# A change to a kernel

A Trainium2 kernel in Tile. Each change is traced through the code before it is run; then its result is given, and at the end why.

## The inputs

The reference program's inputs, by name, type and shape:

~~~text
x: float32 [8, 256, 256]
ctx_1024: float32 [8, 256, 256]
L0_attn_Wq: float32 [6, 256, 256]
L0_attn_bq: float32 [6, 256]
L0_attn_Wk: float32 [6, 256, 256]
L0_attn_bk: float32 [6, 256]
L0_attn_Wv: float32 [6, 256, 256]
L0_attn_bv: float32 [6, 256]
L0_attn_Wo: float32 [6, 256, 256]
L0_attn_bo: float32 [6, 256]
L0_attn_g1: float32 [6, 256]
L0_attn_be1: float32 [6, 256]
L0_attn_W1: float32 [6, 256, 1024]
L0_attn_b1: float32 [6, 1024]
L0_attn_W2: float32 [6, 1024, 256]
L0_attn_b2: float32 [6, 256]
L0_attn_g2: float32 [6, 256]
L0_attn_be2: float32 [6, 256]
L0_attn_gf: float32 [256]
L0_attn_bf: float32 [256]
L0_xattn_wq1: float32 [16, 16, 16]
L0_xattn_wk1: float32 [16, 16, 16]
L0_xattn_wq2: float32 [16, 16, 16]
L0_xattn_wk2: float32 [16, 16, 16]
L0_xattn_wv: float32 [16, 16, 16]
L0_xattn_wo: float32 [256, 256]
L0_xattn_gain: float32 []
L0_ffn_cn_w1: float32 [256, 256]
L0_ffn_cn_b1: float32 [256]
L0_ffn_cn_w2: float32 [256, 128]
L0_ffn_cn_b2: float32 [128]
L0_ffn_cn_w3: float32 [128, 64]
L0_ffn_cn_b3: float32 [64]
L0_ffn_cn_w4: float32 [64, 1]
L0_ffn_cn_b4: float32 [1]
L0_ffn_gc_w1: float32 [256, 128]
L0_ffn_gc_b1: float32 [128]
L0_ffn_gc_w2: float32 [128, 64]
L0_ffn_gc_b2: float32 [64]
L0_ffn_gc_w3: float32 [64, 1]
L0_ffn_gc_b3: float32 [1]
L0_ffn_adaptive_range: float32 [1]
~~~

## The kernel

This version passes the check below.

~~~python
import heapq
from contextlib import ExitStack
import concourse.bass as bass
import concourse.tile as tile
from concourse import mybir
from concourse.masks import make_identity
from concourse._compat import with_exitstack
F32 = mybir.dt.float32
F32R = mybir.dt.float32r
I32 = mybir.dt.int32
AF = mybir.ActivationFunctionType
ALU = mybir.AluOpType
AX = mybir.AxisListType
PSUM = bass.MemoryType.PSUM
DRAM = bass.MemoryType.DRAM
NB = 8
NLAY = 6
P = 128
GROUPS = ((0, 1, 2, 3), (4, 5, 6, 7))
T_Q = (0.0, 0.8)
T_S = (1.1, 0.9)
T_W = (2.3, 0.3)
T_F = (2.7, 1.0)
T_U = (0.8, 1.0)
T_FF = 1.0
def run_tasks(tasks):
    heap = [(t0, n, t0, ln, mk, None) for n, (t0, ln, mk) in enumerate(tasks)]
    heapq.heapify(heap)
    while heap:
        t, n, t0, ln, mk, g = heapq.heappop(heap)
        if g is None:
            g = mk()
            if g is None:
                continue
        try:
            f = next(g)
        except StopIteration:
            continue
        heapq.heappush(heap, (t0 + ln * f, n, t0, ln, mk, g))
@with_exitstack
def decoder_kernel(ctx: ExitStack, tc: tile.TileContext, A, out, nlay=NLAY, groups=GROUPS):
    nc = tc.nc
    pe, act, dve, pool, sp = nc.tensor, nc.scalar, nc.vector, nc.gpsimd, nc.sync
    cpool = ctx.enter_context(tc.tile_pool(name="const", bufs=1))
    sbp = ctx.enter_context(tc.tile_pool(name="sb", bufs=1))
    psp = ctx.enter_context(tc.tile_pool(name="ps", bufs=1, space=PSUM))
    drp = ctx.enter_context(tc.tile_pool(name="dr", bufs=1, space=DRAM))
    def C(name, shape, dt=F32):
        return cpool.tile(list(shape), dt, name=name)
    def S(tag, shape, dt=F32, bufs=1):
        return sbp.tile(list(shape), dt, tag=tag, name=tag, bufs=bufs)
    def T2(tag, bufs, dt=F32):
        return S(tag, [P, 2, 256], dt, bufs)
    PSB = {"q": 2, "f": 2, "a": 2, "av": 1, "u": 1}
    def PS(tag="q"):
        return psp.tile([P, 2, 256], F32, tag=tag, name="p_" + tag, bufs=PSB[tag])
    def mm3(o, w, x, start=True, stop=True):
        n = 3 * len(w)
        i = 0
        for (wh, wl), (xh, xl) in zip(w, x):
            for l, r in ((wh, xh), (wh, xl), (wl, xh)):
                pe.matmul(o, lhsT=l, rhs=r, start=start and i == 0, stop=stop and i == n - 1)
                i += 1
    def half(t):
        return slice(t * P, (t + 1) * P)
    xr = [C(f"xr{b}", [P, 2, 256]) for b in range(NB)]
    x_in = A["x"].rearrange("b (t p) d -> b p t d", p=P)
    out_v = out.rearrange("b (t p) d -> b p t d", p=P)
    sp.dma_start(out=xr[groups[0][0]], in_=x_in[groups[0][0]])
    ident = C("ident", [P, P])
    make_identity(nc, ident)
    maskT = C("maskT", [P, P])
    pool.memset(maskT, 1.0)
    pool.affine_select(maskT, maskT, [[-1, P]], ALU.is_ge, 0.0, base=0, channel_multiplier=1)
    maskT = maskT.unsqueeze(1).to_broadcast([P, 2, P])
    onesr = C("onesr", [P, P], F32R)
    pool.memset(onesr.bitcast(F32), 1.0)
    npass = nlay * len(groups)
    W = {}
    raws = {}
    def wload(kind, w, j=0):
        if w >= npass:
            return
        l = w % nlay
        r = T2("wraw", 2)
        if kind == "o":
            v = A["L0_attn_Wo"][l].rearrange("(g q c m) n -> q c m g n", q=2, c=2, m=16)
            for q in range(2):
                for c in range(2):
                    sp.dma_start(out=r[c * 64:(c + 1) * 64, q, :], in_=v[q, c])
        elif kind in "qkv":
            sp.dma_start(out=r, in_=A["L0_attn_W" + kind][l].rearrange("(k p) n -> p k n", p=P))
        elif kind == "1":
            sp.dma_start(out=r, in_=A["L0_attn_W1"][l].rearrange("(k p) (j n) -> j p k n", p=P, n=256)[j])
        else:
            sp.dma_start(out=r, in_=A["L0_attn_W2"][l].rearrange("(j k p) n -> j p k n", p=P, k=2)[j])
        raws[kind, w, j] = r
    def wprep(kind, w, j=0):
        if w >= npass:
            return
        r = raws.pop((kind, w, j))
        tag = {"1": "w1", "2": "w2"}.get(kind, "wa")
        h = T2(tag + "h", 4, F32R)
        lo = T2(tag + "l", 4, F32R)
        if kind in "qk":
            rv = r.rearrange("p k (m h d) -> p (k m) d h", m=2, h=8)
            hv = h.rearrange("p k (m d h) -> p (k m) d h", m=2, h=8)
            lv = lo.rearrange("p k (m d h) -> p (k m) d h", m=2, h=8)
        else:
            rv, hv, lv = r, h, lo
        dve.tensor_copy(hv, rv)
        pool.tensor_tensor(lv, rv, hv, ALU.subtract)
        W[kind, w, j] = (h, lo)
    bqk = C("bqk", [P, 2, NLAY, 2])
    nbqk = C("nbqk", [P, 2, NLAY, 2])
    bqk1 = C("bqk1", [P, 2, NLAY, 2])
    bcol = C("bcol", [P, 72])
    rowd = drp.tile([3, NLAY, 2, 256], F32, name="rowd")
    def prep_biases():
        qkraw = T2("hf", 3).rearrange("p a b -> p (a b)")[0:24, 0:P]
        sp.dma_start(out=qkraw[0:12], in_=A["L0_attn_bq"].rearrange("l (c p) -> (l c) p", p=P))
        sp.dma_start(out=qkraw[12:24], in_=A["L0_attn_bk"].rearrange("l (c p) -> (l c) p", p=P))
        qkp = T2("hf", 3).rearrange("p a b -> p (a b)")[0:24, 0:P]
        dve.tensor_copy(qkp.rearrange("r (d h) -> r d h", h=8), qkraw.rearrange("r (h d) -> r d h", h=8))
        pt = PS()
        pe.transpose(pt[:, 0, 0:24], qkp, ident[0:24, 0:24])
        dve.tensor_copy(bqk.rearrange("p a l c -> p (a l c)"), pt[:, 0, 0:24])
        dve.tensor_scalar(nbqk, bqk, -1.0, None, ALU.mult)
        dve.tensor_scalar(bqk1, bqk, 1.0, None, ALU.add)
        craw = T2("hf", 3).rearrange("p a b -> p (a b)")[0:72, 0:P]
        sp.dma_start(out=craw[0:48], in_=A["L0_attn_b1"].rearrange("l (c p) -> (l c) p", p=P))
        sp.dma_start(out=craw[48:60], in_=A["L0_attn_be1"].rearrange("l (c p) -> (l c) p", p=P))
        sp.dma_start(out=craw[60:72], in_=A["L0_attn_be2"].rearrange("l (c p) -> (l c) p", p=P))
        pt = PS()
        pe.transpose(pt[:, 0, 0:72], craw, ident[0:72, 0:72])
        dve.tensor_copy(bcol, pt[:, 0, 0:72])
        ra = T2("hf", 3)[0:18, 0, :]
        rb = T2("hf", 3)[0:18, 0, :]
        pool.memset(rb, 0.0)
        sp.dma_start(out=ra[0:6], in_=A["L0_attn_bv"])
        sp.dma_start(out=ra[6:12], in_=A["L0_attn_bo"])
        sp.dma_start(out=ra[12:18], in_=A["L0_attn_b2"])
        sp.dma_start(out=rb[7:12], in_=A["L0_attn_be2"][0:5])
        sp.dma_start(out=rb[12:18], in_=A["L0_attn_be1"])
        dve.tensor_tensor(ra, ra, rb, ALU.add)
        rh = T2("fh", 2, F32R)[0:18, 0, :]
        rl = T2("fl", 2, F32R)[0:18, 0, :]
        dve.tensor_copy(rh, ra)
        dve.tensor_tensor(rl, ra, rh, ALU.subtract)
        for i, t in enumerate((rh, rl)):
            sp.dma_start(out=rowd.rearrange("s l i n -> i (s l) n")[i], in_=t.bitcast(F32))
    rows, gb = {}, {}
    def rload(w):
        if w >= npass:
            return
        l = w % nlay
        t = S("rows", [66, 256], F32R, bufs=2)
        for s in range(3):
            sp.dma_start(out=t.bitcast(F32)[32 * s:32 * s + 2], in_=rowd[s, l])
        rows[w] = t
        for which in "12":
            t = S("gb" + which, [P, 256], bufs=2)
            sp.dma_start(out=t, in_=A["L0_attn_g" + which][l].unsqueeze(0).to_broadcast([P, 256]))
            gb[which, w] = t.unsqueeze(1).to_broadcast([P, 2, 256])
    def b1col(l, f):
        return bcol[:, l * 8 + f:l * 8 + f + 1]
    def be1col(l, c):
        return bcol[:, 48 + l * 2 + c:49 + l * 2 + c]
    def be2col(l, c):
        return bcol[:, 60 + l * 2 + c:61 + l * 2 + c]
    def rowbias(o, s, w):
        pe.matmul(o, lhsT=onesr[32 * s:32 * s + 2, :], rhs=rows[w][32 * s:32 * s + 2, :], start=False, stop=True)
    def rstd_of(var, n, eps=1e-5):
        v = S("nv", [P, 32], bufs=2)[:, 0:n]
        t = S("nt", [P, 32], bufs=2)[:, 0:n]
        z = S("nz", [P, 32], bufs=3)[:, 0:n]
        dve.tensor_scalar(v, var, eps, None, ALU.add)
        dve.tensor_scalar(t.bitcast(I32), v.bitcast(I32), 1, None, ALU.logical_shift_right)
        dve.tensor_scalar(z.bitcast(I32), t.bitcast(I32), -1, 0x5F3759DF, ALU.mult, ALU.add)
        for _ in range(3):
            dve.tensor_tensor(t, z, z, ALU.mult)
            dve.scalar_tensor_tensor(t, t, -0.5, v, ALU.mult, ALU.mult)
            dve.scalar_tensor_tensor(z, t, 1.5, z, ALU.add, ALU.mult)
        return z
    def normalize(y):
        st = S("bst", [P, 2, 6], bufs=2)
        mv = S("bmv", [P, 2, 2], bufs=2)
        for t in range(2):
            dve.bn_stats(st[:, t, :], y[:, t, :])
        for t in range(2):
            dve.bn_aggr(mv[:, t, :], st[:, t, :])
        z = rstd_of(mv[:, :, 1], 2)
        for t in range(2):
            dve.tensor_scalar(y[:, t, :], y[:, t, :], mv[:, t, 0:1], z[:, t:t + 1], ALU.subtract, ALU.mult)
    def transposed(y, tag="q"):
        pt = PS(tag)
        for t in range(2):
            for c in range(2):
                pe.transpose(pt[:, c, half(t)], y[:, t, half(c)], ident)
        return pt
    def to_T(y, bias, tag="q"):
        pt = transposed(y, tag)
        h = T2("xTh", 2, F32R)
        lo = T2("xTl", 2, F32R)
        if bias is None:
            act.activation(h, pt, AF.Identity)
            dve.tensor_tensor(lo, pt, h, ALU.subtract)
        else:
            for c in range(2):
                act.activation(h[:, c, :], pt[:, c, :], AF.Identity, bias=bias(c))
                dve.scalar_tensor_tensor(lo[:, c, :], pt[:, c, :], bias(c), h[:, c, :], ALU.add, ALU.subtract)
        return h, lo
    st = {}
    stq = [C(f"stq{i}", [P, 8, 256], F32R) for i in range(2)]
    stk = [C(f"stk{i}", [P, 8, 256], F32R) for i in range(2)]
    HB = [(stq[0], stk[0], 0), (stq[0], stk[0], 64), (stq[1], stk[1], 0)]
    HX = [(stq[1], stk[1], 64)]
    vaug = [C(f"vaug{i}", [P, 2, 16, 17]) for i in range(2)]
    for v in vaug:
        pool.memset(v[:, :, :, 16:17], 1.0)
    av_bank = PS("av")
    dve.memset(av_bank, 0.0)
    def stage_q(w, b, k, last):
        l = w % nlay
        tot = 4.4
        done = 0.0
        if l == 0 and k > 0:
            sp.dma_start(out=xr[b], in_=x_in[b])
        xh, xl = to_T(xr[b], None if l == 0 else (lambda c: be2col(l - 1, c)))
        done += 0.25
        yield done / tot
        xs = [(xh[:, c, :], xl[:, c, :]) for c in range(2)]
        hb = [HB[(2 * k + m) % 3] for m in range(2)]
        moves = []
        def move(a, m):
            sk, r0 = hb[m][a], hb[m][2]
            for j in range(3):
                sp.dma_start(out=sk.bitcast(F32)[r0 + 16 * j:r0 + 16 * j + 16], in_=moves[a][j].bitcast(F32)[:, m, :])
        for a, kind in enumerate("qk"):
            wh, wl = W[kind, w, 0]
            ps = PS()
            for m in range(2):
                mm3(ps[:, m, :], [(wh[:, c, half(m)], wl[:, c, half(m)]) for c in range(2)], xs)
                if m == 0:
                    done += 0.65
                    yield done / tot
            e = T2("hf", 3)
            for m in range(2):
                act.activation(e[:, m, :], ps[:, m, :], AF.Relu, scale=-1.0, bias=nbqk[:, a, l, m:m + 1])
            act.activation(e, e, AF.Exp, scale=-1.0)
            for m in range(2):
                dve.scalar_tensor_tensor(e[:, m, :], ps[:, m, :], bqk1[:, a, l, m:m + 1], e[:, m, :], ALU.add, ALU.max)
            h = T2("fh", 2, F32R)
            lo = T2("fl", 2, F32R)
            dve.tensor_copy(h, e)
            pool.tensor_tensor(lo, e, h, ALU.subtract)
            parts = (h, h, lo) if kind == "q" else (lo, h, h)
            moves.append(parts)
            move(a, 0)
            if last:
                wprep(kind, w + 1)
            done += 0.65
            yield done / tot
        wh, wl = W["v", w, 0]
        ps = PS()
        va = vaug[k % 2]
        for t in range(2):
            mm3(ps[:, t, :], [(xh[:, c, half(t)], xl[:, c, half(t)]) for c in range(2)],
                [(wh[:, c, :], wl[:, c, :]) for c in range(2)], stop=False)
            rowbias(ps[:, t, :], 0, w)
            done += 0.75
            if t == 0:
                yield done / tot
        act.copy(va[:, :, :, 0:16], ps.rearrange("p t (h m) -> p t h m", m=16))
        for a in range(2):
            move(a, 1)
        if last:
            wprep("v", w + 1)
        st[b] = dict(hb=hb, v=va)
        yield 1.0
    def stage_s(w, b, k):
        tot = 6.9
        done = 0.0
        d = st[b]
        hb, va = d["hb"], d["v"]
        avs = S("avs", [P, 4, 256])
        pend = []
        o = av_bank
        def av(hg):
            pr = pend[:2]
            del pend[:2]
            for jt in (1, 0):
                for c in range(4):
                    a1, a0 = pr[c // 2]
                    n = 256 if jt else 128
                    pe.matmul(o[32 * c:32 * c + 17, hg % 2, 0:n], lhsT=va[:, jt, 4 * hg + c, :],
                              rhs=(a1 if jt else a0)[:, c % 2, :], start=jt == 1, stop=jt == 0,
                              tile_position=(0, 32 * c))
            if hg % 2 == 1:
                act.copy(avs[:, hg - 1:hg + 1, :], o)
        for pr in range(8):
            p1 = PS("a")
            p0 = PS("a")
            for jt, pp in ((1, p1), (0, p0)):
                for e in range(2):
                    h = 2 * pr + e
                    (tq, tk, r0), s = hb[h // 8], h % 8
                    pe.matmul(pp[:, e, :], lhsT=tk[r0:r0 + 48, s, half(jt)], rhs=tq[r0:r0 + 48, s, :],
                              start=True, stop=True)
            a1 = T2("a1", 3)
            a0 = S("a0", [P, 2, P], bufs=3)
            act.copy(a1, p1)
            pool.affine_select(a1[:, :, P:256], a1[:, :, P:256], [[0, 2], [-1, P]], ALU.is_ge, 0.0, base=0, channel_multiplier=1)
            dve.tensor_tensor(a0, p0[:, :, 0:P], maskT, ALU.mult)
            pend.append((a1, a0))
            done += 0.44
            yield done / tot
            if pr >= 3 and pr % 2 == 1:
                av(pr // 2 - 1)
                done += 0.84
                yield done / tot
        av(3)
        num = T2("num", 1, F32R)
        numf = num.bitcast(F32)
        rb = T2("rb2", 1, F32R)
        rd = S("rd", [P, 32], bufs=2)
        for c in range(4):
            sp.dma_start(out=numf[(c % 2) * 64:(c % 2) * 64 + 64, c // 2, :], in_=avs[32 * c:32 * c + 16])
        sp.dma_start(out=rd, in_=avs[16:128:32])
        dve.tensor_scalar(rd, rd, 1e-6, None, ALU.add)
        dve.reciprocal(rd, rd)
        drt = drp.tile([4, 4, 256], F32, tag="drt", name="drt", bufs=3)
        sp.dma_start(out=drt, in_=rd)
        rbf = rb.bitcast(F32)
        for c in range(4):
            sp.dma_start(out=rbf[(c % 2) * 64:(c % 2) * 64 + 64, c // 2, :], in_=drt[c].unsqueeze(0).to_broadcast([16, 4, 256]))
        of = T2("hf", 3)
        dve.tensor_tensor(of, numf, rbf, ALU.mult)
        dve.tensor_copy(num, of)
        pool.tensor_tensor(rb, of, num, ALU.subtract)
        d["o"] = (num, rb)
        yield 1.0
    def stage_w(w, b, k, last):
        oh, ol = st[b]["o"]
        wh, wl = W["o", w, 0]
        ps = PS()
        for t in range(2):
            mm3(ps[:, t, :], [(oh[:, c, half(t)], ol[:, c, half(t)]) for c in range(2)],
                [(wh[:, c, :], wl[:, c, :]) for c in range(2)], stop=False)
            rowbias(ps[:, t, :], 1, w)
            yield 0.3 + 0.3 * t
        if last:
            wprep("o", w + 1)
        y = xr[b]
        dve.tensor_tensor(y, ps, y, ALU.add)
        normalize(y)
        pool.tensor_tensor(y, y, gb["1", w], ALU.mult)
        yield 1.0
    def stage_f(w, b, k, last):
        l = w % nlay
        tot = 11.0
        done = 0.0
        xh, xl = to_T(xr[b], lambda c: be1col(l, c), "f")
        xs = [(xh[:, c, :], xl[:, c, :]) for c in range(2)]
        done += 0.25
        yield done / tot
        hs = []
        for j in range(4):
            wh, wl = W["1", w, j]
            ps = PS("f")
            for m in range(2):
                mm3(ps[:, m, :], [(wh[:, c, half(m)], wl[:, c, half(m)]) for c in range(2)], xs)
                done += 0.65
                if m == 0:
                    yield done / tot
            hf = T2("hf", 3)
            for m in range(2):
                act.activation(hf[:, m, :], ps[:, m, :], AF.Gelu, bias=b1col(l, 2 * j + m))
            hh = T2("hh", 4, F32R)
            hl = T2("hl", 4, F32R)
            dve.tensor_copy(hh, hf)
            (pool if j % 2 == 0 else dve).tensor_tensor(hl, hf, hh, ALU.subtract)
            hs.append((hh, hl))
            yield done / tot
            if last:
                wprep("1", w + 1, j)
                if j < 2:
                    wload("1", w + 1, j + 2)
                else:
                    wload("2", w + 1, j - 2)
        ps = PS("f")
        for t in range(2):
            for j in range(4):
                wh, wl = W["2", w, j]
                hh, hl = hs[j]
                mm3(ps[:, t, :], [(hh[:, c, half(t)], hl[:, c, half(t)]) for c in range(2)],
                    [(wh[:, c, :], wl[:, c, :]) for c in range(2)], start=j == 0, stop=False)
                done += 0.65
                if last and t == 1:
                    wprep("2", w + 1, j)
                    if j < 2:
                        wload("2", w + 1, j + 2)
                if j < 3:
                    yield done / tot
            rowbias(ps[:, t, :], 2, w)
            yield done / tot
        y = xr[b]
        dve.tensor_tensor(y, ps, y, ALU.add)
        normalize(y)
        pool.tensor_tensor(y, y, gb["2", w], ALU.mult)
        yield 1.0
    XA = {}
    gain = C("gain", [P, 1])
    def prep_xattn():
        sp.dma_start(out=gain, in_=A["L0_xattn_gain"].unsqueeze(0).to_broadcast([P, 1]))
        bdm = S("ocx", [P, 2, 256], bufs=1).rearrange("p a b -> p (a b)")[:, 0:P]
        pool.memset(bdm, 1.0)
        bd3 = bdm.rearrange("p (h d) -> p h d", d=16)
        pool.affine_select(bd3, bd3, [[-16, 8], [0, 16]], ALU.is_ge, 0.0, base=0, channel_multiplier=1)
        pool.affine_select(bd3, bd3, [[16, 8], [0, 16]], ALU.is_ge, 0.0, base=15, channel_multiplier=-1)
        def blocks(mat, c, perm=False):
            raw = S("wxr", [P, 16], bufs=2)
            sp.dma_start(out=raw, in_=A["L0_xattn_" + mat].rearrange("(c h) e d -> c (h e) d", c=2)[c])
            bd = S("wxb", [P, P], bufs=2)
            dve.tensor_tensor(bd.rearrange("p (h d) -> p h d", h=8), raw.unsqueeze(1).to_broadcast([P, 8, 16]), bd3, ALU.mult)
            if not perm:
                return bd
            bp = S("wxb", [P, P], bufs=2)
            dve.tensor_copy(bp.rearrange("p (x d h) -> p x d h", x=2, h=4), bd.rearrange("p (x h d) -> p x d h", x=2, h=4))
            return bp
        mh, ml = C("xmh", [P, 2, 256], F32R), C("xml", [P, 2, 256], F32R)
        pt = PS()
        for mp in range(2):
            for c in range(2):
                pe.matmul(pt[:, mp, half(c)], lhsT=blocks(f"wq{mp + 1}", c), rhs=blocks(f"wk{mp + 1}", c), start=True, stop=True)
        for mp in range(2):
            def pv(a):
                return a[:, mp, :].rearrange("p (ch h d) -> p ch d h", ch=4, h=4)
            def qv(a):
                return a[:, mp, :].rearrange("p (ch d h) -> p ch d h", ch=4, h=4)
            act.copy(qv(mh), pv(pt))
            dve.tensor_tensor(qv(ml), pv(pt), qv(mh), ALU.subtract)
        wv = C("xwv", [P, 2, P])
        pt = PS()
        for c in range(2):
            pe.transpose(pt[:, 0, half(c)], blocks("wv", c, True), ident)
        dve.tensor_copy(wv, pt[:, 0, :].rearrange("p (c n) -> p c n", c=2))
        wo = drp.tile([P, 2, 256], F32, name="xwo")
        raw = T2("hf", 3)
        sp.dma_start(out=raw, in_=A["L0_xattn_wo"].rearrange("(t p) f -> p t f", p=P))
        pt = transposed(raw)
        wt = T2("hf", 3)
        dve.tensor_copy(wt, pt)
        sp.dma_start(out=wo, in_=wt)
        XA.update(mh=mh, ml=ml, wv=wv, wo=wo)
    rowb = {}
    def prep_rows():
        for nm, src in (("be2", A["L0_attn_be2"][nlay - 1]), ("gf", A["L0_attn_gf"]), ("bf", A["L0_attn_bf"])):
            t = C("row_" + nm, [P, 256])
            sp.dma_start(out=t, in_=src.unsqueeze(0).to_broadcast([P, 256]))
            rowb[nm] = t.unsqueeze(1).to_broadcast([P, 2, 256])
    def stage_p(b):
        y = xr[b]
        x0 = T2("hf", 3)
        sp.dma_start(out=x0, in_=x_in[b])
        pool.tensor_tensor(x0, x0, rowb["bf"], ALU.add)
        pool.tensor_tensor(y, y, rowb["be2"], ALU.add)
        normalize(y)
        pool.tensor_tensor(y, y, rowb["gf"], ALU.mult)
        pool.tensor_tensor(y, y, x0, ALU.add)
        yield 0.6
        normalize(y)
        yield 1.0
    xst = {}
    def stage_u(b, c, hh, hx, lean):
        tq, tk, r0 = hx
        ups = ["u"] if lean else ["u", "f", "a", "f", "a", "q"]
        nps = [0]
        def UP():
            nps[0] += 1
            return PS(ups[nps[0] % len(ups)])
        if hh == 0:
            cx = S("cx", [P, 2, P], bufs=1)
            sp.dma_start(out=cx, in_=A["ctx_1024"].rearrange("b (t p) d -> b p t d", p=P)[b, :, :, half(c)])
            cq = S("cq", [P, 2, P], bufs=1)
            dve.tensor_copy(cq.rearrange("p t (x d h) -> p (t x) d h", x=2, h=4), cx.rearrange("p t (x h d) -> p (t x) d h", x=2, h=4))
            pt = UP()
            for t in range(2):
                pe.transpose(pt[:, 0, half(t)], xr[b][:, t, half(c)], ident)
                pe.transpose(pt[:, 1, half(t)], cq[:, t, :], ident)
            xh = T2("xch", 1, F32R)
            xl = T2("xcl", 1, F32R)
            cf = S("cq", [P, 2, P], bufs=1).rearrange("p t n -> p (t n)")
            act.copy(xh, pt)
            dve.tensor_tensor(xl, pt, xh, ALU.subtract)
            act.copy(cf, pt[:, 1, :])
            yield 0.03
            ps = UP()
            for mp in range(2):
                cs = half(c)
                mm3(ps[:, mp, :], [(XA["mh"][:, mp, cs], XA["ml"][:, mp, cs])], [(xh[:, 0, :], xl[:, 0, :])])
            qh = T2("xqh", 1, F32R)
            ql = T2("xql", 1, F32R)
            act.copy(qh, ps)
            dve.tensor_tensor(ql, ps, qh, ALU.subtract)
            yield 0.06
            ps = UP()
            for t in range(2):
                pe.matmul(ps[:, 0, half(t)], lhsT=cf[:, half(t)], rhs=XA["wv"][:, c, :], start=True, stop=True)
            vx = S("vx", [P, 2, P], bufs=1)
            act.copy(vx, ps[:, 0, :].rearrange("p (t n) -> p t n", t=2))
            if c == 0:
                xst[b] = {"oc": T2("ocx", 1)}
            xst[b].update(k=(xh, xl), q=(qh, ql), v=vx)
            yield 0.08
        d = xst[b]
        (kh, kl), (qh, ql), vx, oc = d["k"], d["q"], d["v"], d["oc"]
        rs = slice(64 * hh, 64 * hh + 64)
        for j in range(3):
            o = slice(r0 + 16 * j, r0 + 16 * j + 16)
            for mp in range(2):
                sp.dma_start(out=tq.bitcast(F32)[o, 4 * mp:4 * mp + 4, :], in_=(qh, qh, ql)[j].bitcast(F32)[rs, mp, :])
            sp.dma_start(out=tk.bitcast(F32)[o, 0:4, :], in_=(kl, kh, kh)[j].bitcast(F32)[rs, 1, :])
        yield 0.2
        def scores(h, s):
            p = T2("pp", 3) if lean else T2("hh", 4)
            nm = S("nm", [P, 2], bufs=3)
            sm = S("sm", [P, 2], bufs=3)
            ps = UP()
            for mp in range(2):
                pe.matmul(ps[:, mp, :], lhsT=tq[r0:r0 + 48, 4 * mp + h, half(s)], rhs=tk[r0:r0 + 48, h, :],
                          start=True, stop=True)
            dve.tensor_reduce(nm, ps, AX.X, ALU.max)
            dve.tensor_scalar(nm, nm, -0.25, None, ALU.mult)
            for mp in range(2):
                act.activation(p[:, mp, :], ps[:, mp, :], AF.Exp, bias=nm[:, mp:mp + 1], scale=0.25,
                               accum_out=sm[:, mp:mp + 1])
            return p, sm
        def combine(p, sm):
            dve.reciprocal(sm, sm)
            dve.tensor_scalar(sm[:, 1:2], sm[:, 1:2], gain, None, ALU.mult)
            pool.tensor_scalar(p[:, 1, :], p[:, 1, :], sm[:, 1:2], 0.0, ALU.mult, ALU.add)
            dve.scalar_tensor_tensor(p[:, 0, :], p[:, 0, :], sm[:, 0:1], p[:, 1, :], ALU.mult, ALU.subtract)
        def turn(h, pr):
            pt = UP()
            for s in range(2):
                for t in range(2):
                    pe.transpose(pt[:, t, half(s)], pr[s][:, 0, half(t)], ident)
            aT = T2("aT", 1) if lean else T2("hl", 4)
            act.copy(aT, pt)
            return h, pt, aT
        def values(h, pt, aT):
            hl = 4 * hh + h
            for s in range(2):
                for t in range(2):
                    pe.matmul(pt[:, s, 0:16], lhsT=aT[:, t, half(s)], rhs=vx[:, t, hl * 16:hl * 16 + 16],
                              start=t == 0, stop=t == 1)
            c0 = (8 * c + hl) * 16
            dve.tensor_copy(oc[:, :, c0:c0 + 16], pt[:, :, 0:16])
        for h in range(4):
            pr = []
            for s in range(2):
                p, sm = scores(h, s)
                pr.append(p)
                yield 0.2 + 0.2 * h + 0.05 * (s + 1)
                combine(p, sm)
            tn = turn(h, pr)
            yield 0.2 + 0.2 * h + 0.15
            values(*tn)
            yield 0.2 + 0.2 * (h + 1)
    def stage_xo(b):
        oc = xst[b]["oc"]
        sm = S("osm", [P, 32], bufs=2)
        vr = S("ovr", [P, 32], bufs=2)
        sq = T2("hf", 3)
        o3 = oc.rearrange("p t (h m) -> p (t h) m", m=16)
        s3 = sq.rearrange("p t (h m) -> p (t h) m", m=16)
        dve.tensor_reduce(sm, o3, AX.X, ALU.add)
        dve.tensor_scalar(sm, sm, 1.0 / 16, None, ALU.mult)
        dve.tensor_tensor(o3, o3, sm.unsqueeze(2).to_broadcast([P, 32, 16]), ALU.subtract)
        act.activation(sq, oc, AF.Square)
        dve.tensor_reduce(vr, s3, AX.X, ALU.add)
        dve.tensor_scalar(vr, vr, 1.0 / 16, None, ALU.mult)
        z = rstd_of(vr, 32)
        dve.tensor_tensor(o3, o3, z.unsqueeze(2).to_broadcast([P, 32, 16]), ALU.mult)
        wo = T2("hf", 3)
        sp.dma_start(out=wo, in_=XA["wo"])
        yield 0.4
        pt = transposed(oc)
        oT = T2("hf", 3)
        act.copy(oT, pt)
        ps = PS()
        for t in range(2):
            for c in range(2):
                pe.matmul(ps[:, t, :], lhsT=oT[:, c, half(t)], rhs=wo[:, c, :], start=c == 0, stop=c == 1)
        y = xr[b]
        dve.tensor_tensor(y, ps, y, ALU.add)
        normalize(y)
        yield 1.0
    FW = {}
    def prep_ffn():
        def keep(nm, shape, src, parts=P):
            t = C("f_" + nm, [P] + shape)
            sp.dma_start(out=t[0:parts], in_=src)
            FW[nm] = t[0:parts]
        def col(x):
            return x.unsqueeze(1)
        keep("c1", [2, 256], A["L0_ffn_cn_w1"].rearrange("(k p) n -> p k n", p=P))
        keep("c2", [2, P], A["L0_ffn_cn_w2"].rearrange("(k p) n -> p k n", p=P))
        keep("c3", [64], A["L0_ffn_cn_w3"])
        keep("w4", [1], A["L0_ffn_cn_w4"], 64)
        keep("g2", [64], A["L0_ffn_gc_w2"])
        keep("g3", [1], A["L0_ffn_gc_w3"], 64)
        keep("cb1", [2], A["L0_ffn_cn_b1"].rearrange("(c p) -> p c", p=P))
        keep("cb2", [1], col(A["L0_ffn_cn_b2"]))
        keep("cb3", [1], col(A["L0_ffn_cn_b3"]), 64)
        keep("gb1", [1], col(A["L0_ffn_gc_b1"]))
        keep("gb2", [1], col(A["L0_ffn_gc_b2"]), 64)
        for nm, src in (("cb4", "cn_b4"), ("gb3", "gc_b3"), ("ar", "adaptive_range")):
            keep(nm, [1], A["L0_ffn_" + src].unsqueeze(0).to_broadcast([P, 1]))
        for nm in ("cb4", "gb3"):
            dve.tensor_scalar(FW[nm], FW[nm], 0.5, None, ALU.mult)
        ars = C("f_ars", [P, 3])
        dve.tensor_scalar(ars[:, 0:1], FW["ar"], 0.3, None, ALU.mult)
        dve.tensor_scalar(ars[:, 1:2], FW["ar"], 0.7, None, ALU.mult)
        FW["ars"] = ars
    fst = {}
    def stage_ff(b, cyc):
        if cyc == 0:
            fst[b] = {"o": xr[b]}
        d = fst[b]
        o = d["o"]
        pt = transposed(o)
        xf = T2("hf", 3)
        act.copy(xf, pt)
        if cyc == 0:
            sm = S("gsum", [P, 2], bufs=2)
            dve.tensor_reduce(sm, pt, AX.X, ALU.add)
            dve.tensor_scalar(sm, sm, 1.0 / 256, None, ALU.mult)
            w1 = T2("hf", 3)[:, :, 0:P]
            sp.dma_start(out=w1, in_=A["L0_ffn_gc_w1"].rearrange("(k p) n -> p k n", p=P))
        yield 0.1
        ps = PS()
        for m in range(2):
            for c in range(2):
                pe.matmul(ps[:, m, :], lhsT=FW["c1"][:, c, half(m)], rhs=xf[:, c, :], start=c == 0, stop=c == 1)
        hf = T2("hf", 3)
        for m in range(2):
            act.activation(hf[:, m, :], ps[:, m, :], AF.Gelu, bias=FW["cb1"][:, m:m + 1])
        if cyc == 0:
            pg = PS()
            for c in range(2):
                pe.matmul(pg[:, 0, 0:1], lhsT=w1[:, c, :], rhs=sm[:, c:c + 1], start=c == 0, stop=c == 1)
            g1 = S("gg1", [P, 1], bufs=2)
            act.activation(g1, pg[:, 0, 0:1], AF.Gelu, bias=FW["gb1"])
        yield 0.5
        ps = PS()
        for c in range(2):
            pe.matmul(ps[:, 0, :], lhsT=FW["c2"][:, c, :], rhs=hf[:, c, :], start=c == 0, stop=c == 1)
        h2 = T2("hf", 3)[:, 0, :]
        act.activation(h2, ps[:, 0, :], AF.Gelu, bias=FW["cb2"])
        if cyc == 0:
            pg = PS()
            pe.matmul(pg[0:64, 0, 0:1], lhsT=FW["g2"], rhs=g1, start=True, stop=True)
            g2 = S("gg2", [64, 1], bufs=2)
            act.activation(g2, pg[0:64, 0, 0:1], AF.Gelu, bias=FW["gb2"])
        yield 0.7
        ps = PS()
        pe.matmul(ps[0:64, 0, :], lhsT=FW["c3"], rhs=h2, start=True, stop=True)
        h3 = T2("hf", 3)[0:64, 0, :]
        act.activation(h3, ps[0:64, 0, :], AF.Gelu, bias=FW["cb3"])
        if cyc == 0:
            pg = PS()
            pe.matmul(pg[:, 0, 0:1], lhsT=g2.to_broadcast([64, P]), rhs=FW["g3"], start=True, stop=True)
            gt = S("gt", [P, 1], bufs=2)
            act.activation(gt, pg[:, 0, 0:1], AF.Tanh, bias=FW["gb3"], scale=0.5)
            base = S("base", [P, 1], bufs=4)
            dve.scalar_tensor_tensor(base, gt, 1.0, FW["ars"][:, 1:2], ALU.add, ALU.mult)
            dve.tensor_tensor(base, base, FW["ar"], ALU.subtract)
            dve.tensor_scalar(base, base, 0.1, None, ALU.add)
            d["base"] = base
        yield 0.8
        pz = PS()
        for t in range(2):
            pe.matmul(pz[:, 0, t:t + 1], lhsT=h3[:, half(t)], rhs=FW["w4"], start=True, stop=True)
        cp = S("cp", [P, 4], bufs=2)
        act.activation(cp[:, 0:2], pz[:, 0, 0:2], AF.Tanh, bias=FW["cb4"], scale=0.5)
        dve.tensor_scalar(cp[:, 0:2], cp[:, 0:2], 1.0, FW["ars"][:, 0:1], ALU.add, ALU.mult)
        dve.tensor_scalar(cp[:, 0:2], cp[:, 0:2], d["base"], None, ALU.add)
        dve.tensor_scalar(cp[:, 2:4], cp[:, 0:2], -1.0, None, ALU.mult)
        yield 0.9
        no = T2("fo", 2)
        for t in range(2):
            for q, src, neg in ((0, 2, 0), (1, 3, 2), (2, 0, 2), (3, 1, 0)):
                qs, ss = slice(64 * q, 64 * q + 64), slice(64 * src, 64 * src + 64)
                dve.scalar_tensor_tensor(no[:, t, qs], o[:, t, ss], cp[:, neg + t:neg + t + 1], o[:, t, qs], ALU.mult, ALU.add)
        if cyc == 2:
            y = xr[b]
            dve.tensor_tensor(y, y, no, ALU.add)
            normalize(y)
            sp.dma_start(out=out_v[b], in_=y)
        d["o"] = no
        yield 1.0
    tasks = []
    def hook(t, f):
        tasks.append((t, 0.0, f))
    base = 0.0
    k = 0
    ready = {}
    for gi, grp in enumerate(groups):
        n = len(grp)
        per = max(n, 4)
        for l in range(nlay):
            w = gi * nlay + l
            for i, b in enumerate(grp):
                s = base + i
                last = i == n - 1
                tasks.append((s, T_Q[1], lambda w=w, b=b, k=k, last=last: stage_q(w, b, k, last)))
                tasks.append((s + T_S[0], T_S[1], lambda w=w, b=b, k=k: stage_s(w, b, k)))
                tasks.append((s + T_W[0], T_W[1], lambda w=w, b=b, k=k, last=last: stage_w(w, b, k, last)))
                tasks.append((s + T_F[0], T_F[1], lambda w=w, b=b, k=k, last=last: stage_f(w, b, k, last)))
                ready[b] = s + T_F[0] + T_F[1] + 0.3
                k += 1
            def loads(w=w):
                for kk in "qkv":
                    wload(kk, w + 1)
                rload(w + 1)
            def loado(w=w):
                wload("o", w + 1)
                wload("1", w + 1, 0)
                wload("1", w + 1, 1)
            hook(base + n - 1, loads)
            hook(base + n - 1 + T_W[0] - 0.5, loado)
            base += per
    end1 = base - per + n - 1 + T_F[0] + T_F[1]
    s = 0.0
    nu = 0
    for grp in groups:
        for b in grp:
            r = ready[b]
            tasks.append((r, 0.3, lambda b=b: stage_p(b)))
            s = max(s, r + 0.5)
            for c in range(2):
                for hh in range(2):
                    lean = s < end1
                    hxs = HX if lean else HX + HB
                    hx = hxs[nu % len(hxs)]
                    nu += 1
                    tasks.append((s, 1.0 if lean else T_U[1], lambda b=b, c=c, hh=hh, hx=hx, lean=lean: stage_u(b, c, hh, hx, lean)))
                    s += 1.0 if lean else T_U[0]
            tasks.append((s + 0.4, 0.5, lambda b=b: stage_xo(b)))
            for cyc in range(3):
                tasks.append((s + 1 + cyc * T_FF, T_FF, lambda b=b, cyc=cyc: stage_ff(b, cyc)))
    first_post = min(ready.values())
    hook(max(first_post - 4, 3), prep_rows)
    hook(max(first_post - 3, 4), prep_xattn)
    hook(max(first_post - 2, 5), prep_ffn)
    for kk in "qkv":
        wload(kk, 0)
    wprep("q", 0)
    prep_biases()
    for kk in "kv":
        wprep(kk, 0)
    rload(0)
    wload("o", 0)
    wload("1", 0, 0)
    wload("1", 0, 1)
    def first1():
        wprep("o", 0)
        for j in range(4):
            wprep("1", 0, j)
            if j < 2:
                wload("1", 0, j + 2)
            else:
                wload("2", 0, j - 2)
    def first2():
        for j in range(4):
            wprep("2", 0, j)
            if j < 2:
                wload("2", 0, j + 2)
    hook(0.9, first1)
    hook(1.6, first2)
    run_tasks(tasks)
_INS = [
    "x", "ctx_1024",
    "L0_attn_Wq", "L0_attn_bq", "L0_attn_Wk", "L0_attn_bk", "L0_attn_Wv", "L0_attn_bv", "L0_attn_Wo", "L0_attn_bo",
    "L0_attn_g1", "L0_attn_be1", "L0_attn_W1", "L0_attn_b1", "L0_attn_W2", "L0_attn_b2", "L0_attn_g2", "L0_attn_be2",
    "L0_attn_gf", "L0_attn_bf",
    "L0_xattn_wq1", "L0_xattn_wk1", "L0_xattn_wq2", "L0_xattn_wk2", "L0_xattn_wv", "L0_xattn_wo", "L0_xattn_gain",
    "L0_ffn_cn_w1", "L0_ffn_cn_b1", "L0_ffn_cn_w2", "L0_ffn_cn_b2", "L0_ffn_cn_w3", "L0_ffn_cn_b3", "L0_ffn_cn_w4", "L0_ffn_cn_b4",
    "L0_ffn_gc_w1", "L0_ffn_gc_b1", "L0_ffn_gc_w2", "L0_ffn_gc_b2", "L0_ffn_gc_w3", "L0_ffn_gc_b3", "L0_ffn_adaptive_range",
]
def kernel(**inputs):
    import numpy as _np
    import concourse.bacc as _bacc
    from concourse.bass_utils import run_bass_kernel_spmd as _run
    nc = _bacc.Bacc("TRN2", target_bir_lowering=False, num_devices=1)
    arrays, args = {}, {}
    for name in _INS:
        a = _np.ascontiguousarray(inputs[name])
        if a.ndim == 0:
            a = a.reshape(1)
        arrays[f"in_{name}_dram"] = a
        args[name] = nc.dram_tensor(f"in_{name}_dram", a.shape, mybir.dt.from_np(a.dtype), kind="ExternalInput").ap()
    out = nc.dram_tensor("out_0_dram", (8, 256, 256), F32, kind="ExternalOutput").ap()
    with tile.TileContext(nc, schedule_with_timeline_sim=True) as tc:
        decoder_kernel(tc, args, out)
    r = _run(nc, [arrays], core_ids=[0])
    return r.results[0]["out_0_dram"]
~~~

## The check

Each version is built for the chip and then run in the instruction-level simulator with its race detector on. The run must end, and the outputs must be finite and agree with the reference within bounds. A version can fail by a data race, a semaphore race, a deadlock, NaN or inf, wrong values, a read of memory that it has not written, or a refusal by the build. The simulator fills memory that was never written with NaN and refuses most reads of bytes that still belong to an earlier tile. Tile gives a tile its slot at its first write; tiles of one tag take their slots in the order in which the code first writes them, while other ready work may be reordered; a deadlock over slots is found when the kernel is built.

## Change 1, to the kernel above

~~~diff
--- before.py
+++ after.py
@@ -16,7 +16,7 @@
 NB = 8
 NLAY = 6
 P = 128
-GROUPS = ((0, 1, 2, 3), (4, 5, 6, 7))
+GROUPS = ((0, 1, 2, 3, 4, 5, 6, 7),)
 T_Q = (0.0, 0.8)
 T_S = (1.1, 0.9)
 T_W = (2.3, 0.3)
@@ -158,8 +158,10 @@
         for s in range(3):
             sp.dma_start(out=t.bitcast(F32)[32 * s:32 * s + 2], in_=rowd[s, l])
         rows[w] = t
-        for which in "12":
-            t = S("gb" + which, [P, 256], bufs=2)
+    def gload(which, w):
+        if w < npass:
+            l = w % nlay
+            t = S("gb" + which, [P, 256], bufs=1)
             sp.dma_start(out=t, in_=A["L0_attn_g" + which][l].unsqueeze(0).to_broadcast([P, 256]))
             gb[which, w] = t.unsqueeze(1).to_broadcast([P, 2, 256])
     def b1col(l, f):
@@ -215,6 +217,10 @@
     stk = [C(f"stk{i}", [P, 8, 256], F32R) for i in range(2)]
     HB = [(stq[0], stk[0], 0), (stq[0], stk[0], 64), (stq[1], stk[1], 0)]
     HX = [(stq[1], stk[1], 64)]
+    H4 = HB + HX
+    KX = (nlay - 1) * len(groups[0])
+    for t in stk:
+        pool.memset(t.bitcast(F32), 1.0)
     vaug = [C(f"vaug{i}", [P, 2, 16, 17]) for i in range(2)]
     for v in vaug:
         pool.memset(v[:, :, :, 16:17], 1.0)
@@ -230,7 +236,7 @@
         done += 0.25
         yield done / tot
         xs = [(xh[:, c, :], xl[:, c, :]) for c in range(2)]
-        hb = [HB[(2 * k + m) % 3] for m in range(2)]
+        hb = [H4[(2 * k + m) % 4] if k < KX else HB[(2 * k + m) % 3] for m in range(2)]
         moves = []
         def move(a, m):
             sk, r0 = hb[m][a], hb[m][2]
@@ -308,7 +314,7 @@
                     pe.matmul(pp[:, e, :], lhsT=tk[r0:r0 + 48, s, half(jt)], rhs=tq[r0:r0 + 48, s, :],
                               start=True, stop=True)
             a1 = T2("a1", 3)
-            a0 = S("a0", [P, 2, P], bufs=3)
+            a0 = S("a0", [P, 2, P], bufs=2)
             act.copy(a1, p1)
             pool.affine_select(a1[:, :, P:256], a1[:, :, P:256], [[0, 2], [-1, P]], ALU.is_ge, 0.0, base=0, channel_multiplier=1)
             dve.tensor_tensor(a0, p0[:, :, 0:P], maskT, ALU.mult)
@@ -355,6 +361,8 @@
         dve.tensor_tensor(y, ps, y, ALU.add)
         normalize(y)
         pool.tensor_tensor(y, y, gb["1", w], ALU.mult)
+        if last:
+            gload("1", w + 1)
         yield 1.0
     def stage_f(w, b, k, last):
         l = w % nlay
@@ -408,6 +416,8 @@
         dve.tensor_tensor(y, ps, y, ALU.add)
         normalize(y)
         pool.tensor_tensor(y, y, gb["2", w], ALU.mult)
+        if last:
+            gload("2", w + 1)
         yield 1.0
     XA = {}
     gain = C("gain", [P, 1])
@@ -419,13 +429,13 @@
         pool.affine_select(bd3, bd3, [[-16, 8], [0, 16]], ALU.is_ge, 0.0, base=0, channel_multiplier=1)
         pool.affine_select(bd3, bd3, [[16, 8], [0, 16]], ALU.is_ge, 0.0, base=15, channel_multiplier=-1)
         def blocks(mat, c, perm=False):
-            raw = S("wxr", [P, 16], bufs=2)
+            raw = T2("hf", 3)[:, 0, 0:16]
             sp.dma_start(out=raw, in_=A["L0_xattn_" + mat].rearrange("(c h) e d -> c (h e) d", c=2)[c])
-            bd = S("wxb", [P, P], bufs=2)
+            bd = T2("fh", 2, F32R).bitcast(F32)[:, 0, 0:P]
             dve.tensor_tensor(bd.rearrange("p (h d) -> p h d", h=8), raw.unsqueeze(1).to_broadcast([P, 8, 16]), bd3, ALU.mult)
             if not perm:
                 return bd
-            bp = S("wxb", [P, P], bufs=2)
+            bp = T2("fl", 2, F32R).bitcast(F32)[:, 0, 0:P]
             dve.tensor_copy(bp.rearrange("p (x d h) -> p x d h", x=2, h=4), bd.rearrange("p (x h d) -> p x d h", x=2, h=4))
             return bp
         mh, ml = C("xmh", [P, 2, 256], F32R), C("xml", [P, 2, 256], F32R)
@@ -433,13 +443,12 @@
         for mp in range(2):
             for c in range(2):
                 pe.matmul(pt[:, mp, half(c)], lhsT=blocks(f"wq{mp + 1}", c), rhs=blocks(f"wk{mp + 1}", c), start=True, stop=True)
+        mf = T2("hf", 3)
         for mp in range(2):
-            def pv(a):
-                return a[:, mp, :].rearrange("p (ch h d) -> p ch d h", ch=4, h=4)
-            def qv(a):
-                return a[:, mp, :].rearrange("p (ch d h) -> p ch d h", ch=4, h=4)
-            act.copy(qv(mh), pv(pt))
-            dve.tensor_tensor(qv(ml), pv(pt), qv(mh), ALU.subtract)
+            act.mul(mf[:, mp, :].rearrange("p (ch d h) -> p ch d h", ch=4, h=4),
+                    pt[:, mp, :].rearrange("p (ch h d) -> p ch d h", ch=4, h=4), 0.25)
+        dve.tensor_copy(mh, mf)
+        dve.tensor_tensor(ml, mf, mh, ALU.subtract)
         wv = C("xwv", [P, 2, P])
         pt = PS()
         for c in range(2):
@@ -452,6 +461,7 @@
         wt = T2("hf", 3)
         dve.tensor_copy(wt, pt)
         sp.dma_start(out=wo, in_=wt)
+        prep_vx()
         XA.update(mh=mh, ml=ml, wv=wv, wo=wo)
     rowb = {}
     def prep_rows():
@@ -472,102 +482,118 @@
         normalize(y)
         yield 1.0
     xst = {}
+    vx = [C(f"vx{i}", [P, 2, 8, 32]) for i in range(2)]
+    def prep_vx():
+        for v in vx:
+            pool.memset(v, 0.0)
+            pool.memset(v[:, :, :, 16:17], 1.0)
+    nun = [0]
     def stage_u(b, c, hh, hx, lean):
         tq, tk, r0 = hx
-        ups = ["u"] if lean else ["u", "f", "a", "f", "a", "q"]
-        nps = [0]
+        ring = "u" if lean else "qfau"
         def UP():
-            nps[0] += 1
-            return PS(ups[nps[0] % len(ups)])
+            nun[0] += 1
+            return PS(ring[nun[0] % len(ring)])
         if hh == 0:
             cx = S("cx", [P, 2, P], bufs=1)
             sp.dma_start(out=cx, in_=A["ctx_1024"].rearrange("b (t p) d -> b p t d", p=P)[b, :, :, half(c)])
             cq = S("cq", [P, 2, P], bufs=1)
-            dve.tensor_copy(cq.rearrange("p t (x d h) -> p (t x) d h", x=2, h=4), cx.rearrange("p t (x h d) -> p (t x) d h", x=2, h=4))
+            pool.tensor_copy(cq.rearrange("p t (x d h) -> p (t x) d h", x=2, h=4), cx.rearrange("p t (x h d) -> p (t x) d h", x=2, h=4))
             pt = UP()
             for t in range(2):
                 pe.transpose(pt[:, 0, half(t)], xr[b][:, t, half(c)], ident)
                 pe.transpose(pt[:, 1, half(t)], cq[:, t, :], ident)
-            xh = T2("xch", 1, F32R)
-            xl = T2("xcl", 1, F32R)
-            cf = S("cq", [P, 2, P], bufs=1).rearrange("p t n -> p (t n)")
-            act.copy(xh, pt)
-            dve.tensor_tensor(xl, pt, xh, ALU.subtract)
-            act.copy(cf, pt[:, 1, :])
-            yield 0.03
+            if lean:
+                xs = T2("pp", 4, F32R)
+                cs = T2("xc", 1, F32R)
+                qh, ql = T2("xqh", 1, F32R), T2("xql", 1, F32R)
+            else:
+                xs, cs = T2("wah", 4, F32R), T2("wal", 4, F32R)
+                qh, ql = T2("wah", 4, F32R), T2("wal", 4, F32R)
+            cf = S("cx", [P, 2, P], bufs=1).rearrange("p t n -> p (t n)")
+            for i, z in enumerate((xs, cs)):
+                act.copy(z[:, 0, :], pt[:, i, :])
+                dve.tensor_tensor(z[:, 1, :], pt[:, i, :], z[:, 0, :], ALU.subtract)
+            dve.tensor_copy(cf, pt[:, 1, :])
+            yield 0.06
             ps = UP()
             for mp in range(2):
-                cs = half(c)
-                mm3(ps[:, mp, :], [(XA["mh"][:, mp, cs], XA["ml"][:, mp, cs])], [(xh[:, 0, :], xl[:, 0, :])])
-            qh = T2("xqh", 1, F32R)
-            ql = T2("xql", 1, F32R)
+                mm3(ps[:, mp, :], [(XA["mh"][:, mp, half(c)], XA["ml"][:, mp, half(c)])], [(xs[:, 0, :], xs[:, 1, :])])
             act.copy(qh, ps)
             dve.tensor_tensor(ql, ps, qh, ALU.subtract)
-            yield 0.06
+            yield 0.12
             ps = UP()
             for t in range(2):
                 pe.matmul(ps[:, 0, half(t)], lhsT=cf[:, half(t)], rhs=XA["wv"][:, c, :], start=True, stop=True)
-            vx = S("vx", [P, 2, P], bufs=1)
-            act.copy(vx, ps[:, 0, :].rearrange("p (t n) -> p t n", t=2))
+            va = vx[(2 * b + c) % 2]
+            act.copy(va[:, :, :, 0:16], ps[:, 0, :].rearrange("p (t h m) -> p t h m", t=2, m=16))
             if c == 0:
-                xst[b] = {"oc": T2("ocx", 1)}
-            xst[b].update(k=(xh, xl), q=(qh, ql), v=vx)
-            yield 0.08
+                xst[b] = {"oc": T2("ocx", 1 if lean else 1)}
+            xst[b].update(k=cs, q=(qh, ql), v=va)
+            yield 0.18
         d = xst[b]
-        (kh, kl), (qh, ql), vx, oc = d["k"], d["q"], d["v"], d["oc"]
+        ck, (qh, ql), va, oc = d["k"], d["q"], d["v"], d["oc"]
         rs = slice(64 * hh, 64 * hh + 64)
         for j in range(3):
             o = slice(r0 + 16 * j, r0 + 16 * j + 16)
-            for mp in range(2):
-                sp.dma_start(out=tq.bitcast(F32)[o, 4 * mp:4 * mp + 4, :], in_=(qh, qh, ql)[j].bitcast(F32)[rs, mp, :])
-            sp.dma_start(out=tk.bitcast(F32)[o, 0:4, :], in_=(kl, kh, kh)[j].bitcast(F32)[rs, 1, :])
-        yield 0.2
-        def scores(h, s):
-            p = T2("pp", 3) if lean else T2("hh", 4)
-            nm = S("nm", [P, 2], bufs=3)
-            sm = S("sm", [P, 2], bufs=3)
-            ps = UP()
-            for mp in range(2):
-                pe.matmul(ps[:, mp, :], lhsT=tq[r0:r0 + 48, 4 * mp + h, half(s)], rhs=tk[r0:r0 + 48, h, :],
-                          start=True, stop=True)
-            dve.tensor_reduce(nm, ps, AX.X, ALU.max)
-            dve.tensor_scalar(nm, nm, -0.25, None, ALU.mult)
-            for mp in range(2):
-                act.activation(p[:, mp, :], ps[:, mp, :], AF.Exp, bias=nm[:, mp:mp + 1], scale=0.25,
-                               accum_out=sm[:, mp:mp + 1])
-            return p, sm
-        def combine(p, sm):
-            dve.reciprocal(sm, sm)
-            dve.tensor_scalar(sm[:, 1:2], sm[:, 1:2], gain, None, ALU.mult)
-            pool.tensor_scalar(p[:, 1, :], p[:, 1, :], sm[:, 1:2], 0.0, ALU.mult, ALU.add)
-            dve.scalar_tensor_tensor(p[:, 0, :], p[:, 0, :], sm[:, 0:1], p[:, 1, :], ALU.mult, ALU.subtract)
-        def turn(h, pr):
-            pt = UP()
+            sp.dma_start(out=tq.bitcast(F32)[o], in_=(qh, qh, ql)[j].bitcast(F32)[rs])
+            sp.dma_start(out=tk.bitcast(F32)[o, 0:4, :], in_=ck.bitcast(F32)[rs, (1, 0, 0)[j], :])
+        yield 0.3
+        nm = S("nm", [P, 2, 8], bufs=2)
+        for h in range(4):
             for s in range(2):
+                ps = UP()
+                for mp in range(2):
+                    pe.matmul(ps[:, mp, :], lhsT=tq[r0:r0 + 48, 2 * h + mp, half(s)], rhs=tk[r0:r0 + 48, h, :],
+                              start=True, stop=True)
+                dve.tensor_reduce(nm[:, s, 2 * h:2 * h + 2], ps, AX.X, ALU.max)
+                yield 0.3 + 0.025 * (2 * h + s + 1)
+        nx = S("nx", [P, 2, 2, 8], F32R, bufs=2)
+        dve.tensor_scalar(nx[:, :, 0, :], nm, -1.0, None, ALU.mult)
+        dve.scalar_tensor_tensor(nx[:, :, 1, :], nm, -1.0, nx[:, :, 0, :], ALU.mult, ALU.subtract)
+        pt = UP()
+        for s in range(2):
+            pe.transpose(pt[0:16, 0, half(s)], nx.bitcast(F32)[:, s].rearrange("p j n -> p (j n)"), ident)
+        mx = (T2("aT", 1) if lean else T2("hh", 4, F32R).bitcast(F32))[0:16, 0, :]
+        dve.tensor_copy(mx, pt[0:16, 0, :])
+        sp.dma_start(out=tq.bitcast(F32)[r0 + 48:r0 + 50], in_=mx)
+        yield 0.55
+        o = None
+        for mp in range(2):
+            es = []
+            for h in range(4):
+                ps = UP()
                 for t in range(2):
-                    pe.transpose(pt[:, t, half(s)], pr[s][:, 0, half(t)], ident)
-            aT = T2("aT", 1) if lean else T2("hl", 4)
-            act.copy(aT, pt)
-            return h, pt, aT
-        def values(h, pt, aT):
-            hl = 4 * hh + h
+                    pe.matmul(ps[:, t, :], lhsT=tk[r0:r0 + 50, h, half(t)], rhs=tq[r0:r0 + 50, 2 * h + mp, :],
+                              start=True, stop=True)
+                e = T2("pp" if lean else ("w1h", "w1l")[h % 2], 4, F32R).bitcast(F32)
+                act.activation(e, ps, AF.Exp)
+                es.append(e)
+                yield 0.55 + 0.2 * mp + 0.05 * h
+            if o is None:
+                o = UP()
+            for t in range(2):
+                for h in range(4):
+                    pe.matmul(o[32 * h:32 * h + 32, mp, :], lhsT=va[:, t, 4 * hh + h, :], rhs=es[h][:, t, :],
+                              start=t == 0, stop=t == 1, tile_position=(0, 32 * h))
+            yield 0.75 + 0.2 * mp
+        ov = T2("aT", 1) if lean else T2("hh", 4, F32R).bitcast(F32)
+        act.copy(ov, o)
+        pt = UP()
+        for mp in range(2):
             for s in range(2):
-                for t in range(2):
-                    pe.matmul(pt[:, s, 0:16], lhsT=aT[:, t, half(s)], rhs=vx[:, t, hl * 16:hl * 16 + 16],
-                              start=t == 0, stop=t == 1)
-            c0 = (8 * c + hl) * 16
-            dve.tensor_copy(oc[:, :, c0:c0 + 16], pt[:, :, 0:16])
-        for h in range(4):
-            pr = []
-            for s in range(2):
-                p, sm = scores(h, s)
-                pr.append(p)
-                yield 0.2 + 0.2 * h + 0.05 * (s + 1)
-                combine(p, sm)
-            tn = turn(h, pr)
-            yield 0.2 + 0.2 * h + 0.15
-            values(*tn)
-            yield 0.2 + 0.2 * (h + 1)
+                pe.transpose(pt[:, mp, half(s)], ov[:, mp, half(s)], ident)
+        p5 = pt.rearrange("p m (s h n) -> p m s h n", s=2, h=4)
+        rc = S("rc", [P, 2, 2, 4], bufs=2)
+        dve.reciprocal(rc, p5[:, :, :, :, 16])
+        dve.tensor_scalar(rc[:, 1], rc[:, 1], gain, None, ALU.mult)
+        c0 = (8 * c + 4 * hh) * 16
+        og = oc[:, :, c0:c0 + 64].rearrange("p s (h n) -> p s h n", h=4)
+        o2 = S("o2", [P, 2, 4, 16], bufs=1)
+        for mp, dst in ((0, og), (1, o2)):
+            dve.tensor_tensor(dst, p5[:, mp, :, :, 0:16], rc[:, mp].unsqueeze(3).to_broadcast([P, 2, 4, 16]), ALU.mult)
+        pool.tensor_tensor(og, og, o2, ALU.subtract)
+        yield 1.0
     def stage_xo(b):
         oc = xst[b]["oc"]
         sm = S("osm", [P, 32], bufs=2)
@@ -762,6 +788,8 @@
     for kk in "kv":
         wprep(kk, 0)
     rload(0)
+    gload("1", 0)
+    gload("2", 0)
     wload("o", 0)
     wload("1", 0, 0)
     wload("1", 0, 1)
~~~

### Trace

1. The diff, in order.
 - `GROUPS` becomes one group of eight: `npass` 6, `per` 8.
 - `gload` splits out of `rload`; `gb1` and `gb2` go to one slot each.
 - `H4` and `KX = (nlay - 1) * len(groups[0])` = 40; the `stk` tiles are memset to 1.0.
 - `hb` uses four slots below `KX`, three from there on.
 - `a0` goes from 3 to 2 slots.
 - `gload("1", w + 1)` and `gload("2", w + 1)` follow the last gain multiplies.
 - `blocks` borrows `hf`, `fh`, `fl`; `mh`/`ml` are built from `mf`, scaled by 0.25.
 - `prep_vx` and two constant `vx` tiles appear.
 - `stage_u` is rewritten: PSUM ring `"u"` or `"qfau"`, max rows 48 and 49, transposed scores, tile `o`.
 - Two `gload` calls join the prologue.

2. SBUF space, as the old version is near the limit. Removed bytes per partition: gains 2048, `a0` 1024, `wxr`/`wxb` 128 + 1024, old `vx` 1024, `xch`/`xcl` 4096, old `nm`/`sm` 48; total 9392. Added: constant `vx` 2 x 2048 = 4096, `xc` 2048, one more `pp` 2048, `nm` 128, `nx` 256, `rc` 128, `o2` 512; total 9216. The sum falls by 176 bytes, and padding of the small old slots only helps. No refusal for space.

3. Gains with one slot. The reader of `gb["1", w]` for the last batch is `pool.tensor_tensor(y, y, gb["1", w], ALU.mult)`, and `gload("1", w + 1)` comes after it in the same step. Earlier batches' stage_w steps come before, at lower times. The next layer's first reader is at base + 8 + 2.3 and the load is at about base + 9.6 (7 + 2.3 + 0.3). The reader's last step, at 8 + 2.3 + 0.18 = base + 10.48, follows it. For `gb2`, the load is near 7 + 3.7 = 10.7 and the next reader near 11.6. Both are written before they are read.

4. `a0` with two slots. `pend` gains one pair per head pair, and `av` first runs after pr = 3, popping two. Before that, pr = 0, 1, 2, 3 have each written an `a0`. With two slots, the third `a0` waits for the first's reader, which is `av(0)`. Could `av(0)` wait on it in turn? `av(pr // 2 - 1)` with pr = 3 is `av(0)`, and it needs only `pend[:2]`, i.e. pr 0 and 1. Its matmuls, however, stand in the code after the score matmuls of pr 2 and 3 on TensorE. Those scores use `PS("a")`, two banks, and p0 of pr 2 must be evacuated into the third `a0` before pr 3 can have the banks. If TensorE were held to code order, this would be a cycle: scores of pr 3 wait for banks, banks for `a0`, `a0` for `av(0)`, `av(0)` behind the scores. Since Tile may reorder ready work while first writes keep order only within one tag, `av(0)` depends on pr 0 and 1 alone and can be issued earlier. `a1` already has this form: three slots with four written before `av(0)`. So this is not certain to lock.

5. The attention slots at the `KX` switch. k = 39 (layer 4, batch 7) takes `H4[78 % 4]` = `HB[2]` for heads 0 to 7. k = 40 takes `HB[80 % 3]` = `HB[2]` for its own m = 0. stage_s of k = 39 starts at 40.1; its pr 2 runs at 40.1 + 0.9 x 0.88/6.9 = 40.215 and pr 3 at 40.272. stage_q of k = 40 runs `move(a, 0)` for q in the step popped at 40 + 0.8 x 0.9/4.4 = 40.164. The write of `stq[1]` rows 0 to 47 is therefore traced before the reads for heads 4 to 7 of k = 39. Tile keeps the traced order, so no race results, but those heads use batch 0's q. This is a value fault, provided the kernel is built and runs.

6. The new `stage_u` operands. `tq[r0:r0 + 50]` and `tk[r0:r0 + 50]` start at partition 0 or 64. Rows 48 and 49 of `tk` hold 1.0 from the memset, since moves fill 48 rows only. `tq` rows 48 and 49 come from `mx`: partitions ordered (j, n), n = 2h + mp, matching `2 * h + mp`. `tq[o]` from `qh[rs]` gives d, then 2h + mp, the same index. `vx` columns 17 to 31 are zeroed by `prep_vx` at 41, before stage_u at 44.5. GpSimd touches only SBUF in `pool.tensor_copy` and in the subtract of `o2`. The operands agree.

7. PSUM tiles of `stage_u`, lean case. ready[0] = 40 + 2.7 + 1.0 + 0.3 = 44 and s = 44.5; end1 = 40 + 7 + 3.7 = 50.7, so the first unit is lean. `ring = "u"`, and `PSB` still has `"u": 1`: each `UP()` takes the single bank.
 - nm loop: each `ps` is read by `tensor_reduce` and then free; the next follows.
 - mp = 0: four `ps`, each freed by its Exp. Then `o = UP()`, first written by the `tile_position` matmuls into `o[..., 0, :]`.
 - mp = 1, h = 0: `ps = UP()` is again tag `u`, and needs `o`'s slot.
 - `o` is not finished: `if o is None` keeps it, `o[32 * h:32 * h + 32, mp, :]` is written again for mp = 1, and `act.copy(ov, o)` reads it after.

8. Can `o` be released earlier? A tile is released after all its accessors. Those include the mp = 1 matmuls, whose `rhs=es[h][:, t, :]` comes from `act.activation(e, ps, AF.Exp)` on the waiting `ps`. So `ps` waits for `o`, `o` for `es`, and `es` for `ps`. Reordering cannot help: first writes of tag `u` keep code order and `o` comes first. The cycle holds on every schedule.

9. The non-lean ring `"qfau"` has four entries. `o` is followed by four `ps`, and the fourth returns to `o`'s tag; if that is `u`, with one bank, the same cycle occurs.

10. Ranking. The slot cycle of step 8 is met when the kernel is built, in the first lean unit. The overwritten q of step 5 would be seen only after a run. The forecast is a deadlock over the single `u` bank.

Verdict before the run: it deadlocks (chance of passing: 2 in 100).

### Result

The version deadlocked.

~~~text
DeadlockException: Deadlock detected!
Tile p_u_19980 (needed by I-19981, InstMatmult from kernel.py::567) is waiting for a slot of tag 'u' of pool 'ps' (bufs=1); all of that tag's slots are held by p_u_19960.
Tile p_f_22271 (needed by I-22272, InstMatmult from kernel.py::62) is waiting for a slot of tag 'f' of pool 'ps' (bufs=2); all of that tag's slots are held by p_f_22103, p_f_22199.
If the tiles on a line above must be live at the same time, raise bufs= for their tag or give some of them another tag.
  line 834, in kernel: with tile.TileContext(nc, schedule_with_timeline_sim=True) as tc:
~~~

## Trying a fix

Steps 7 and 8 hold: tile `p_u_19980`, the next `ps` on tag `u` (bufs=1), waits for `p_u_19960`, the `o` kept for mp = 1. Each half needs its own `o`, copied out at once. Step 5's overwrite at `KX` also stands; the three-slot index needs a shift.

~~~diff
--- before.py
+++ after.py
@@ -237,5 +237,5 @@
         yield done / tot
         xs = [(xh[:, c, :], xl[:, c, :]) for c in range(2)]
-        hb = [H4[(2 * k + m) % 4] if k < KX else HB[(2 * k + m) % 3] for m in range(2)]
+        hb = [H4[(2 * k + m) % 4] if k < KX else HB[(2 * k + m + 1) % 3] for m in range(2)]
         moves = []
         def move(a, m):
@@ -559,5 +559,5 @@
         sp.dma_start(out=tq.bitcast(F32)[r0 + 48:r0 + 50], in_=mx)
         yield 0.55
-        o = None
+        ov = T2("aT", 1) if lean else T2("hh", 4, F32R).bitcast(F32)
         for mp in range(2):
             es = []
@@ -571,13 +571,11 @@
                 es.append(e)
                 yield 0.55 + 0.2 * mp + 0.05 * h
-            if o is None:
-                o = UP()
+            o = UP()
             for t in range(2):
                 for h in range(4):
                     pe.matmul(o[32 * h:32 * h + 32, mp, :], lhsT=va[:, t, 4 * hh + h, :], rhs=es[h][:, t, :],
                               start=t == 0, stop=t == 1, tile_position=(0, 32 * h))
+            act.copy(ov[:, mp, :], o[:, mp, :])
             yield 0.75 + 0.2 * mp
-        ov = T2("aT", 1) if lean else T2("hh", 4, F32R).bitcast(F32)
-        act.copy(ov, o)
         pt = UP()
         for mp in range(2):
~~~

Every `UP()` tile is now used up within its own step, so one `u` bank is enough and the `qfau` ring is covered too. `ov` lives longer, but `mx` has left the `aT` slot by then and no pool grows. At k = 40 the slots become `HB[0]` and `HB[1]`, last read by k = 38. The stall on tag `f` likely follows from blocked unit work. What remains is a fault in the rewritten values that the deadlock hid. Chance of passing: 80 in 100.

The patched version passed the check.

The run confirms that one `u` bank serves both halves once `o` is emptied in the step that fills it; the patched version was not run on a chip. The patch cures the deadlock and keeps the rewrite, at the price of two copies into `ov`. The `f` stall went with no edit to that tag, which agrees with the cause that the try called likely. The `KX` hunk rests on step 5 alone: no run tested it by itself, so it is not proven.

## Why change 1 failed

The deciding rule comes from the code and the build's message: a one-slot tag cannot hold a tile across a later tile of that tag which the first tile's remaining accessors need. Before the change nothing did so. The old `turn` kept its `pt` over a yield, but `values` used that tile up with no `UP()` in between.

On a chip. The build stops while the instructions are being ordered, so no program exists and nothing reaches a chip.

The trace in hindsight. The forecast was right; steps 7 and 8 decided it.

Step 3 is false in "base + 9.6 (7 + 2.3 + 0.3)": that step resumes at fraction 0.6 of 0.3, so the load is traced at base + 9.48. Its conclusion stands.

Step 4 left the lock over `a0` open. Its comparison with `a1` is false: with three slots the scores of pr 3 get their banks without `av(0)`, so `a1` forms no such cycle even in code order. The patched version keeps `a0` at two slots and builds, which settles it.

Step 5's times recount correctly: 40.164 for the q write, 40.215 and 40.272 for the reads. The failing version never ran, and the patched version no longer has the overlap. The runs therefore do not show how large the error would be.

Step 9's non-lean case is not separately named by the message; the patch removes the long hold there too.

To carry over. When a loop keeps an accumulator tile across iterations, check whether tiles drawn from the same tag inside the loop fit beside it in `bufs`, and whether its remaining accessors depend on them.
